# A change to a kernel

A Trainium2 kernel in raw Bass. Each change is traced through the code before it is run; then its result is given, and at the end why.

## The inputs

From the reference program:

~~~python
kernel_name = 'mk_seq_preln_d2_jaxref_r4_c357a1'
~~~

The reference program's inputs, by name, type and shape:

~~~text
L0_attn_x: float32 [4, 1024, 256]
L0_attn_Wp: float32 [256, 256]
L0_attn_bp: float32 [256]
L0_attn_Wq: float32 [256, 256]
L0_attn_bq: float32 [256]
L0_attn_Wk: float32 [256, 256]
L0_attn_bk: float32 [256]
L0_attn_Wv: float32 [256, 256]
L0_attn_bv: float32 [256]
L0_attn_Wo: float32 [256, 256]
L0_attn_bo: float32 [256]
L0_ffn_router_w: float32 [256, 8]
L0_ffn_router_b: float32 [8]
L0_ffn_expert_up: float32 [8, 1024, 256]
L0_ffn_expert_down: float32 [8, 256, 1024]
L1_attn_Wq: float32 [1024, 256]
L1_attn_Wk: float32 [1024, 256]
L1_attn_Wv: float32 [1024, 256]
L1_attn_Wa: float32 [1024, 256]
L1_attn_ba: float32 [1024]
L1_attn_Wb: float32 [16, 256]
L1_attn_bb: float32 [16]
L1_attn_Wg: float32 [16, 256]
L1_attn_bg: float32 [16]
L1_attn_WaR: float32 [1024, 256]
L1_attn_baR: float32 [1024]
L1_attn_Wo: float32 [256, 1024]
L1_attn_ln_w: float32 [256]
L1_attn_ln_b: float32 [256]
L1_ffn_w_gate: float32 [704, 256]
L1_ffn_w_up: float32 [704, 256]
L1_ffn_w_down: float32 [256, 704]
~~~

## The kernel

This version passes the check below. Parts that the changes do not touch are left out, as marked.

~~~python
from contextlib import ExitStack
import numpy as np
import concourse.bass as bass
from concourse import mybir
ALU = mybir.AluOpType
ACT = mybir.ActivationFunctionType
F32 = mybir.dt.float32
BF16 = mybir.dt.bfloat16
U32 = mybir.dt.uint32
AX = mybir.AxisListType.X
P = 128
D = 256
KD = D // P
# ... lines 14 to 24 left out
    def link(self, ins, apart=False):
# ... lines 26 to 41 left out
    def psum(self, name, cols=512):
# ... lines 43 to 57 left out
def attention_and_experts(nc, consts, wf, I):
    w, T, E, F = consts["experts"]
    x_in, wa, B, S, H = consts["attention"]
    DH = D // H
# ... lines 62 to 69 left out
    FB = F // P
    HB = FB // 2
# ... lines 72 to 80 left out
    with ExitStack() as stack:
# ... lines 82 to 139 left out
        oT_psum = m.sem("oT_psum"); oT_ready = m.sem("oT_ready"); xb_ready = m.sem("xb_ready"); proj_psum = m.sem("proj_psum")
# ... lines 141 to 159 left out
        def need(eng, sem, at):
            if at > 0:
                eng.wait_ge(sem, at)
        @block.sync
        def _(sp):
# ... lines 165 to 216 left out
            def load_raw(k):
                src, rows_, cols, _, _ = items[k]
                if k >= 2:
                    sp.wait_ge(w_read, k - 1)
                sp.dma_start(raw[0:rows_, k % 2, 0:cols], src).then_inc(raw_loaded[k % 2], 16)
# ... lines 222 to 304 left out
        def _(dve):
# ... lines 306 to 370 left out
            def result(n):
                need(dve, proj_psum, n + 1)
                need(dve, xb_ready, n + 1)
                need(dve, stored[n % 4], 32 * (n // 4))
                need(dve, z2_ready, 2 * ST * (n // 2 - 1))
                for u, j in enumerate(tiles_of(n)):
                    ins = tt(y[:, (n // 2) % 2, 2 * (n % 2) + u, :], ps_o[:, u * D:(u + 1) * D], x_of(n, j), ALU.add)
                ins.then_inc(y_ready, 1)
# ... lines 379 to 485 left out
            def ratios(k):
                _, n, cols, _, _ = items[k]
# ... lines 488 to 496 left out
            def levels(k):
                _, n, cols, _, _ = items[k]
# ... lines 499 to 505 left out
                tt(blocks(qw[0:n, 0:cols]), blocks(l), scl[0:n, 0:nb_].unsqueeze(2).to_broadcast([n, nb_, FP4_BLOCK]), ALU.mult).then_inc(w_rounded, 1)
# ... lines 507 to 515 left out
        def _(act):
# ... lines 517 to 530 left out
            def turned_out(n):
                need(act, oT_psum, n + 1)
                need(act, proj_psum, n - 1)
                nc.scalar.copy(oT[:, n % 2], ps_oT[:].rearrange("p (k u t) -> p k u t", k=KD, u=2)).then_inc(oT_ready, 1)
# ... lines 535 to 540 left out
            def turned_rows(g, half):
                need(act, zT2_psum, 2 * g + half + 1)
                need(act, logit_psum, g)
                nc.scalar.copy(zT2[:, :, 2 * half:2 * half + 2, :], ps_r[:].rearrange("p (k u t) -> p k u t", k=KD, u=2)).then_inc(zT2_ready, 1)
# ... lines 545 to 570 left out
            def gelu(n, j):
# ... lines 572 to 574 left out
                nc.scalar.activation(hT[:, n % 2, j * HB:(j + 1) * HB, :], ps_up[j].rearrange("p (f t) -> p f t", t=P), ACT.Gelu).then_inc(h_ready, 1)
            def turned_weights(k):
                _, rows_, cols, j, r = items[k]
# ... lines 578 to 599 left out
        def _(pe):
            mm, turn = nc.tensor.matmul, nc.tensor.transpose
# ... lines 602 to 669 left out
            def ranks(g):
# ... lines 671 to 674 left out
                mm(ps_k, ones[:], before[:, b, 0:ST, :].rearrange("p s e -> p (s e)"), start=False, stop=True).then_inc(rank_psum, 1)
# ... lines 676 to 696 left out
            mm(ps_cnt, ones[:], before[:, (GROUPS - 1) % 2, ST, :], start=True, stop=True).then_inc(count_psum, 1)
# ... lines 698 to 732 left out
            def turn_weights(k):
                _, rows_, cols, _, _ = items[k]
# ... lines 735 to 758 left out
C = 32
HG = 4
def delta_consts():
# ... lines 762 to 770 left out
    half = (row[:, None] // 64 == np.arange(2)[None, :]).astype(np.float32)
# ... lines 772 to 778 left out
def chunked_delta(nc, consts):
    w, x_out, B, S, H, DH = consts["delta"]
    DI = H * DH
    NHP = H // 2
    NCH = S // C
    NG = H // HG
    HJ = HG // 2
    GW = HG * DH
    PL = C + 1
    HB = NHP // 2
    GU = ((0, 3), (3, 6), (6, 8))
    with ExitStack() as stack:
        x_in = consts["moe_out"]
        m = Scope(nc, stack, "da")
        ident = m.sb("ident", [P, P]); mhalf = m.sb("mhalf", [P, 1]); cum = m.sb("cum", [P, B * PL]); sel = m.sb("sel", [P, 2]); mask = m.sb("mask", [P, 10 * C])
        _, early_loaded = consts["early"]
        wx, wo = consts["early_tiles"]
        wbg = m.sb("wbg", [P, KD, 2 * H])
        ba = m.sb("ba", [P, 2, DI]); bbg = m.sb("bbg", [P, 2 * H]); lnw = m.sb("lnw", [P, KD]); lnb = m.sb("lnb", [P, KD])
        x = m.sb("x", [P, D]); z = m.sb("z", [P, D]); xz = m.sb("xz", [P, D]); xn = m.sb("xn", [P, D]); xnT = m.sb("xnT", [P, 2, KD, P]); y = m.sb("y", [P, D])
        st = m.sb("st", [P, 2, 6]); mv = m.sb("mv", [P, 2, 2]); ve = m.sb("ve", [P, 2]); rstd = m.sb("rstd", [P, 2])
        sp = m.sb("sp", [P, 2, DI]); KT = m.sb("KT", [P, NHP, P]); QT = m.sb("QT", [P, NHP, P]); v = m.sb("v", [P, DI])
        eG = m.sb("eG", [P, 2, NHP * B * PL]); eGn = m.sb("eGn", [P, 2, NHP * B * PL])
        FSl = m.sb("FSl", [P, HB, 3, P]); FSh = m.sb("FSh", [P, 2, HB, 3, P]); FRl = m.sb("FRl", [P, HB, 2, P]); FRh = m.sb("FRh", [P, 2, HB, 2, P])
        KmT = m.sb("KmT", [P, 2, NHP, P]); Km = m.sb("Km", [P, NG, 2, HJ, P])
        gm = m.sb("gm", [P, 2, NG, 2, 10 * C]); TT = m.sb("TT", [P, C, C])
        M = m.sb("M", [P, 2, NHP, B, DH]); decay = m.sb("decay", [P, 2, 2, NHP, B]); prev_end = m.sb("prev_end", [P, 2, NHP, B])
        W = m.sb("W", [P, 2, 2, HJ, DH]); t1 = m.sb("t1", [P, 2, HJ, DH])
        U = m.sb("U", [P, 2, 2, HJ, DH]); Ub = m.sb("Ub", [P, 2, HJ, B, DH]); o = m.sb("o", [P, 2, GW]); oT = m.sb("oT", [P, NHP, P])
        bg = m.sb("bg", [P, 2 * H]); nsig = m.sb("nsig", [P, 2 * H]); ssm = m.sb("ssm", [P, H]); kinv = m.sb("kinv", [P, H]); k2 = m.sb("k2", [P, H])
        norm = m.sb("norm", [P, 2, H]); cc = m.sb("cc", [P, C]); ncT = m.sb("ncT", [P, C])
        A = m.psum("A", 1024); Bp = m.psum("B", 1024); Cp = m.psum("C"); unit = m.psum("unit", 1536)
        names = ("ready loaded x_loaded var_ready rstd_ready z_ready xz_ready xz_stored xn_ready xT_psum xT_ready a_psum a_ready sp_ready k_psum k_ready q_psum q_ready "
                 "bg_psum bg_ready bge_ready n_psum n_ready sig_ready scal_ready v_psum v_ready vn_ready g_psum g_ready prod_ready decay_ready e_done km_psum km_ready gram_psum gram_done "
                 "tt_ready chain pool_chain cleared w_psum w_ready u_psum u_ready ub_ready p_psum wr_ready ds_psum s_updated dr_psum r_updated "
                 "o_psum o_ready scaled rows_read oT_psum oT_ready out_psum out_ready added").split()
        (ready, loaded, x_loaded, var_ready, rstd_ready, z_ready, xz_ready, xz_stored, xn_ready, xT_psum, xT_ready, a_psum, a_ready, sp_ready, k_psum, k_ready, q_psum, q_ready,
         bg_psum, bg_ready, bge_ready, n_psum, n_ready, sig_ready, scal_ready, v_psum, v_ready, vn_ready, g_psum, g_ready, prod_ready, decay_ready, e_done, km_psum, km_ready, gram_psum, gram_done,
         tt_ready, chain, pool_chain, cleared, w_psum, w_ready, u_psum, u_ready, ub_ready, p_psum, wr_ready, ds_psum, s_updated, dr_psum, r_updated,
         o_psum, o_ready, scaled, rows_read, oT_psum, oT_ready, out_psum, out_ready, added) = [m.sem(n) for n in names]
        sq = eG[:, 1, 0:DI].rearrange("p (h t) -> p h t", t=P)
        un = unit[:].rearrange("p (u c) -> p u c", u=3)
        X = eGn[:, 1, 0:C * C]
        tmp = z[:]
        Xm = X.rearrange("p (t s) -> p t s", t=C)
# ... lines 824 to 833 stand in the diff
        by_head = lambda a: a.rearrange("p (j q e) -> p q j e", q=2, e=DH)
        perm = lambda a: a.rearrange("p (g j q) -> p g q j", j=HJ, q=2)
        wu = A[:].rearrange("p (q k j e) -> p q k j e", q=2, k=4, j=HJ)
        po = Bp[:].rearrange("p (q k j e) -> p q k j e", q=2, k=4, j=HJ)
        of_group = lambda a, g: a.rearrange("p (q j) -> p q j", j=HJ).unsqueeze(3).to_broadcast([P, 2, HJ, DH])
        rows_of = lambda b: slice(b * C, (b + 1) * C)
        feat = lambda q_: slice(DH * q_, DH * (q_ + 1))
        heads = [(b, q_, j) for j in range(HJ) for q_ in range(2) for b in range(B)]
        FSof = lambda par, hp: FSl[:, hp] if hp < HB else FSh[:, par, hp - HB]
        FRof = lambda par, hp: FRl[:, hp] if hp < HB else FRh[:, par, hp - HB]
        once = lambda i, g: i * NG + (g + 1)
        chunk_rows = lambda a, i, b: a[i * C + b * S:i * C + b * S + C, :]
        LOADS, READY = 7, 6
        def need(eng, sem, at):
            if at > 0:
                eng.wait_ge(sem, at)
        def every_period(period):
            for i in range(-1, NCH):
                period(i, i % 2)
        def exists(n):
            return n < NCH
        def flags(i):
            return i >= 0, i + 1 < NCH, i + 2 < NCH, i >= 1
        block = stack.enter_context(nc.Block())
        @block.sync
        def _(sp_):
            rows_ = lambda a: a.partition_broadcast(P)
            def load_x(i):
                for b in range(B):
                    sp_.dma_start(x[b * C:(b + 1) * C, :], chunk_rows(x_in, i, b)).then_inc(x_loaded, 16)
# ... lines 864 to 866 left out
            first = [(mhalf[:], consts["mhalf"]), (ident[:], consts["ident"]),
                     *[(dst[:, kk:kk + 1], w[name][kk * P:(kk + 1) * P].unsqueeze(1)) for dst, name in ((lnw, "ln_w"), (lnb, "ln_b")) for kk in range(KD)]]
# ... lines 869 to 875 left out
            def residual(n):
                need(sp_, xz_ready, n + 1)
                for b in range(B):
                    sp_.dma_start(chunk_rows(x_out, n, b), xz[b * C:(b + 1) * C, :]).then_inc(xz_stored, 16)
            def period(i, par):
                state, prepare, norm, put = flags(i)
# ... lines 882 to 890 left out
        def _(pool):
# ... lines 892 to 900 left out
            def scaled_values(i, par, g):
# ... lines 902 to 904 left out
                nc.gpsimd.tensor_tensor(vg, vg, of_group(norm[:, par, g * HG:(g + 1) * HG], g), ALU.mult).then_inc(vn_ready, 1)
# ... lines 906 to 924 left out
            def put_out(i):
                need(pool, out_ready, i + 1)
                need(pool, xz_stored, i * (16 * B) + 16 * B)
                for b in range(B):
                    pool.dma_start(chunk_rows(x_out, i, b), y[b * C:(b + 1) * C, :], accum_op=ALU.add).then_inc(added, 16)
            def period(i, par):
                state, prepare, norm, put = flags(i)
# ... lines 932 to 953 left out
        def _(dve):
# ... lines 955 to 977 left out
            def add_bias(n, u):
                need(dve, a_psum, n * 4 + u + 1)
                cols = slice((u % 2) * 512, (u % 2 + 1) * 512)
                tt(sp[:, u // 2, cols], un[:, RATE_BANK[u]], ba[:, u // 2, cols], ALU.add).then_inc(a_ready, 1)
            def gates(n):
                need(dve, bg_psum, n + 1)
                tt(bg[:], un[:, 0, 0:2 * H], bbg[:], ALU.add).then_inc(bg_ready, 1)
# ... lines 985 to 987 left out
            def norms_of_keys(n):
                need(dve, n_psum, n + 1)
                nc.vector.tensor_scalar(ssm[:], un[:, 1, 0:H], 1e-24, None, ALU.max).then_inc(n_ready, 1)
# ... lines 991 to 1015 left out
            def gram_out(n, par, g):
                need(dve, gram_psum, once(n, GRAMS.index(g)))
                lo, hi = BANKS[GRAMS.index(g)]
                tt(gm[:, par, g], un[:, lo:hi + 1, 0:10 * C], mask[:].unsqueeze(1).to_broadcast([P, 2, 10 * C]), ALU.mult).then_inc(gram_done, 1)
            def triangle_in(n, par):
# ... lines 1021 to 1026 left out
                c.link(nc.vector.memset(X[:, 0:C * C:C + 1], 1.0))
            def substitute(s0, s1):
                for s in range(s0, s1):
                    below = C - 1 - s
                    t = tmp[:, 0:below * s].rearrange("p (t s) -> p t s", s=s)
                    c.link(tt(t, Xm[:, s + 1:C, s:s + 1].to_broadcast([P, below, s]), Xm[:, s:s + 1, 0:s].to_broadcast([P, below, s]), ALU.mult))
                    c.link(tt(Xm[:, s + 1:C, 0:s], Xm[:, s + 1:C, 0:s], t, ALU.add))
            def triangle_out(n):
                c.link(tt(Xm, Xm, ncT[:].unsqueeze(1).to_broadcast([P, C, C]), ALU.mult))
                need(dve, u_psum, n * (2 * NG))
                nc.vector.transpose(TT[:].rearrange("p r t -> p t r"), Xm).then_inc(tt_ready, 1)
            def state_rows(i, g):
                need(dve, w_psum, once(i, g))
                need(dve, vn_ready, once(i, g))
                tt(W[:, 0], wu[:, :, 0], by_head(v[:, g * GW:(g + 1) * GW]), ALU.subtract).then_inc(w_ready, 1)
            def clipped(i, par, g):
                need(dve, p_psum, once(i, g))
                bound = of_group(norm[:, par, g * HG:(g + 1) * HG], g)
                c.link(tt(t1[:], by_head(v[:, g * GW:(g + 1) * GW]), po[:, :, 0], ALU.subtract))
                c.link(tt(t1[:], t1[:], bound, ALU.min))
                c.link(nc.vector.scalar_tensor_tensor(t1[:], bound, -1.0, t1[:], ALU.mult, ALU.max))
                tt(W[:, 1], wu[:, :, 1], t1[:], ALU.subtract).then_inc(wr_ready, 1)
            def update(i, g, rec):
                need(dve, (ds_psum, dr_psum)[rec], once(i, g))
                st_ = M[:, rec, 2 * g:2 * g + 2].rearrange("p a b c -> p (a b c)")
                tt(st_, Cp[:], st_, ALU.add).then_inc((s_updated, r_updated)[rec], 1)
            def period(i, par):
                state, prepare, norm, put = flags(i)
                n, pn = i + 1, 1 - par
                if state:
                    state_rows(i, 0)
                if norm:
                    norm_first(i + 2)
                if prepare:
# ... lines 1061 to 1071 stand in the diff
                if prepare:
                    gates(n)
# ... lines 1074 to 1089 stand in the diff
                    update(i, 1, 0)
                if norm:
                    add_bias(i + 2, 1)
                if prepare:
                    gram_out(n, pn, 3)
                    decays(pn, 0)
# ... lines 1096 to 1110 stand in the diff
                    update(i, 2, 0)
# ... lines 1112 to 1138 stand in the diff
            dve.wait_ge(loaded, 16 * LOADS)
            for u in range(4):
                add_bias(0, u)
            every_period(period)
        @block.scalar
        def _(act):
            def copy_xT(n, par):
                need(act, xT_psum, n + 1)
                for kk in range(KD):
                    ins = nc.scalar.activation(xnT[:, par, kk, :], un[:, 1, kk * P:(kk + 1) * P], ACT.Identity, bias=lnb[:, kk:kk + 1], scale=lnw[:, kk:kk + 1])
                ins.then_inc(xT_ready, 1)
            def rate_exp(n, u):
                need(act, a_ready, n * 4 + u + 1)
                a = sp[:, u // 2, (u % 2) * 512:(u % 2 + 1) * 512]
                nc.scalar.activation(a, a, ACT.Exp, scale=-1.0).then_inc(e_done, 1)
            def rate_log(n, rec):
                need(act, e_done, n * 4 + 2 * rec + 2)
                nc.scalar.activation(sp[:, rec], sp[:, rec], ACT.Ln, bias=1.0).then_inc(sp_ready, 1)
            def keys(n, half):
                need(act, decay_ready, n)
                need(act, k_psum, n * 2 + half + 1)
                bank = un[:, 1 + half]
                dst = KT[:, half * HB:(half + 1) * HB]
                nc.scalar.copy(dst, bank.rearrange("p (h t) -> p h t", t=P))
                nc.scalar.activation(sq[:, half * HB:(half + 1) * HB], bank.rearrange("p (h t) -> p h t", t=P), ACT.Square).then_inc(k_ready, 1)
            def queries(n, half):
                need(act, q_psum, n * 2 + half + 1)
                nc.scalar.copy(QT[:, half * HB:(half + 1) * HB], un[:, 1 + half].rearrange("p (h t) -> p h t", t=P)).then_inc(q_ready, 1)
            def values(n, half):
                need(act, v_psum, n * 2 + half + 1)
                nc.scalar.copy(v[:, half * 512:(half + 1) * 512], un[:, 1]).then_inc(v_ready, 1)
# ... lines 1170 to 1172 left out
            def growth(n, rec, part):
# ... lines 1174 to 1176 left out
                cols = slice(h0 * B * PL, h1 * B * PL)
                src = un[:, part, 0:(h1 - h0) * B * PL]
                nc.scalar.activation(eG[:, rec, cols], src, ACT.Exp)
                nc.scalar.activation(eGn[:, rec, cols], src, ACT.Exp, scale=-1.0).then_inc(g_ready, 1)
            def turned_keys(n, g):
                need(act, km_psum, once(n, g))
                nc.scalar.copy(Km[:, g].rearrange("p r j t -> p (r j t)"), un[:, KEY_BANK[g]]).then_inc(km_ready, 1)
            def solved(i, g, rec):
                need(act, u_psum, i * (2 * NG) + 2 * g + rec + 1)
                nc.scalar.copy(U[:, rec], wu[:, :, 2 + rec]).then_inc(u_ready, 1)
                need(act, u_ready, i * (2 * NG) + 2 * g + rec + 1)
                if rec == 0:
                    need(act, dr_psum, i * NG + g)
                else:
                    need(act, ds_psum, once(i, g))
                for b in range(B):
                    ins = nc.scalar.copy(Ub[rows_of(b), :, :, b, :], U[rows_of(b), rec])
                ins.then_inc(ub_ready, 1)
            def outputs(i, g):
                need(act, o_psum, once(i, g))
                nc.scalar.copy(by_head(o[:, g % 2, :]), po[:, :, 1]).then_inc(o_ready, 1)
            def turned_outputs(i, g):
                need(act, oT_psum, once(i, g))
                bank = un[:, OUT_BANK[g]]
                nc.scalar.copy(oT[:, 2 * g:2 * g + 2, :], bank[:, 0:2 * P].rearrange("p (h t) -> p h t", t=P)).then_inc(oT_ready, 1)
            def result(i):
                need(act, out_psum, i + 1)
                need(act, added, i * (16 * B))
                nc.scalar.copy(y[:], un[:, 0, 0:D]).then_inc(out_ready, 1)
            def period(i, par):
                state, prepare, norm, put = flags(i)
                n, pn = i + 1, 1 - par
                if prepare:
                    for part in GROWN[0]:
                        growth(n, 0, part)
                if put:
                    turned_outputs(i - 1, 3)
                if prepare:
                    keys(n, 0)
                    keys(n, 1)
                if state:
# ... lines 1218 to 1226 stand in the diff
                if prepare:
                    gate_exp(n)
                    growth(n, 1, 2)
                    growth(n, 1, 1)
                if state:
                    solved(i, 0, 1)
                    outputs(i, 0)
                if prepare:
                    growth(n, 1, 0)
                if norm:
                    copy_xT(i + 2, par)
                if state:
                    solved(i, 1, 0)
                if norm:
# ... lines 1241 to 1279 stand in the diff
            nc.scalar.preload_act_table_set("natural_log_exp_and_others")
            act.wait_ge(cleared, 1)
            copy_xT(0, 0)
            for u in range(4):
                rate_exp(0, u)
            rate_log(0, 0)
            rate_log(0, 1)
            every_period(period)
            turned_outputs(NCH - 1, 3)
            result(NCH - 1)
        @block.tensor
        def _(pe):
            mm = nc.tensor.matmul
            def turn_x(n):
                need(pe, xn_ready, n + 1)
                need(pe, g_ready, (n - 1) * 6 + 5)
# ... lines 1296 to 1316 stand in the diff
                        col = (half * HB + hp) * P
                        ins = mm(bank[:, hp * P:(hp + 1) * P], wx[:, kk, j, col:col + P], xnT[:, par, kk, :], start=(kk == 0), stop=(kk == KD - 1))
                return ins
            def keys(n, par, half):
                need(pe, g_ready, n * 6 + 2 + half)
                turned(un[:, 1 + half], par, 2, half).then_inc(k_psum, 1)
# ... lines 1323 to 1354 stand in the diff
                    if part == 0:
                        need(pe, a_ready, n * 4 + 4)
                        need(pe, km_ready, (n - 1) * NG + 2)
                    elif part == 1:
                        need(pe, v_ready, n * 2)
                    else:
                        need(pe, km_ready, (n - 1) * NG + 3)
                elif part == 0:
                    need(pe, bg_ready, n + 1)
                elif part == 1:
                    need(pe, n_ready, n + 1)
                else:
                    need(pe, q_ready, n * 2 + 2)
                h0, h1 = GU[part]
                bank = un[:, part]
                for hp in range(h0, h1):
                    ins = mm(bank[:, (hp - h0) * B * PL:(hp - h0 + 1) * B * PL], sp[:, rec, hp * P:(hp + 1) * P], cum[:], start=True, stop=True)
                ins.then_inc(g_psum, 1)
            def gram(n, par, g):
# ... lines 1374 to 1378 left out
                else:
                    need(pe, gram_done, once(n, k - 1))
                    if k == 1:
                        need(pe, g_ready, n * 6 + 6)
                    if k < 3 and exists(n + 1):
                        need(pe, a_ready, (n + 1) * 4 + k)
                for rec in range(2):
                    for b, q_, j in heads:
                        f, hp, rw = feat(q_), g * HJ + j, rows_of(b)
                        F, kinds, first = (FSof, 3, 0) if rec == 0 else (FRof, 2, HJ * C)
                        out = un[rw, (lo, hi)[q_], 0:kinds * 4 * C].rearrange("p (k c) -> p k c", k=kinds)[:, :, first + j * C:first + (j + 1) * C]
                        ins = mm(out, KmT[f, rec, hp, rw], F(par, hp)[f, :, rw], start=True, stop=True)
                ins.then_inc(gram_psum, 1)
# ... lines 1392 to 1409 stand in the diff
                    for j in range(HJ):
                        ins = nc.tensor.transpose(bank[:, (rec * HJ + j) * P:(rec * HJ + j + 1) * P], KmT[:, rec, g * HJ + j, :], ident[:])
                ins.then_inc(km_psum, 1)
            def state_rows(i, par, g):
                need(pe, scaled, once(i, g))
                need(pe, u_ready, i * (2 * NG) + 2 * g)
                for rec in range(2):
                    for b, q_, j in heads:
                        f, hp, rw = feat(q_), g * HJ + j, rows_of(b)
                        F = (FSof, FRof)[rec](par, hp)
                        ins = mm(wu[rw, q_, rec, j], F[f, 0, rw], M[f, rec, hp, b, :], start=True, stop=True)
                ins.then_inc(w_psum, 1)
            def state_predicted(i, par, g):
                need(pe, o_ready, i * NG + g)
                for b, q_, j in heads:
                    f, hp, rw = feat(q_), g * HJ + j, rows_of(b)
                    mm(po[rw, q_, 0, j], FSof(par, hp)[f, 1, rw], M[f, 0, hp, b, :], start=(j == 0), stop=False, skip_group_check=True)
            def state_outputs(i, par, g):
                for b, q_, j in heads:
                    f, hp, rw = feat(q_), g * HJ + j, rows_of(b)
                    mm(po[rw, q_, 1, j], FSof(par, hp)[f, 2, rw], M[f, 0, hp, b, :], start=False, stop=False, skip_group_check=True)
                    ins = mm(po[rw, q_, 1, j], FRof(par, hp)[f, 1, rw], M[f, 1, hp, b, :], start=False, stop=False, skip_group_check=True)
                if g == 1:
                    ins.then_inc(rows_read, 1)
            def solve(i, g, rec):
                need(pe, (w_ready, wr_ready)[rec], once(i, g))
                if g == 0 and rec == 0:
                    need(pe, tt_ready, i + 1)
                for b, q_, j in heads:
                    rw = rows_of(b)
                    ins = mm(wu[rw, q_, 2 + rec, j], TT[rw, of_solve(g, q_, rec, j), :], W[rw, rec, q_, j], start=True, stop=True)
                ins.then_inc(u_psum, 1)
            def inner_predicted(i, par, g):
                need(pe, u_ready, i * (2 * NG) + 2 * g + 1)
# ... lines 1444 to 1447 left out
            def inner_outputs(i, par, g, rec):
                if rec == 1:
                    need(pe, u_ready, i * (2 * NG) + 2 * g + 2)
                first = (8, 6)[rec]
                for b, q_, j in heads:
                    rw = rows_of(b)
                    ins = mm(po[rw, q_, 1, j], gm[rw, par, g, q_, (first + j) * C:(first + 1 + j) * C], U[rw, rec, q_, j], start=False, stop=(rec == 1), skip_group_check=True)
                if rec == 1:
                    ins.then_inc(o_psum, 1)
            def state_update(i, g, rec):
                need(pe, ub_ready, i * (2 * NG) + 2 * g + rec + 1)
                need(pe, km_ready, once(i, g))
                if rec == 0:
                    need(pe, r_updated, i * NG + g)
                else:
                    need(pe, s_updated, once(i, g))
                for q_ in range(2):
                    for j in range(HJ):
                        ins = mm(Cp[feat(q_), j * B * DH:(j + 1) * B * DH], Km[:, g, rec, j, DH * q_:DH * (q_ + 1)],
                                 Ub[:, q_, j].rearrange("p b e -> p (b e)"), start=True, stop=True)
                ins.then_inc((ds_psum, dr_psum)[rec], 1)
            def turned_outputs(i, g):
                bank = un[:, OUT_BANK[g]]
                need(pe, o_ready, once(i, g))
                if g == 3:
                    if exists(i + 2):
                        need(pe, g_ready, (i + 2) * 6 + 1)
                    elif exists(i + 1):
                        need(pe, km_ready, once(i + 1, 1))
                    else:
                        need(pe, out_ready, i)
                elif g > 0:
                    need(pe, oT_ready, once(i, g - 1))
                elif exists(i + 1):
                    need(pe, gram_done, once(i + 1, 3))
                else:
                    need(pe, km_ready, once(i, 2))
# ... lines 1485 to 1497 stand in the diff
                if prepare:
                    for part in GROWN[0]:
                        growth(n, 0, part)
                if put:
                    turned_outputs(i - 1, 3)
                if prepare:
                    keys(n, pn, 0)
                    keys(n, pn, 1)
                if state:
# ... lines 1507 to 1523 stand in the diff
                    growth(n, 1, 2)
                    growth(n, 1, 1)
                if state:
                    solve(i, 0, 1)
                    inner_outputs(i, par, 0, 0)
                if prepare:
# ... lines 1530 to 1581 stand in the diff
                    turned_keys(n, 0)
                if state:
                    state_update(i, 2, 1)
# ... lines 1585 to 1608 stand in the diff
                    state_predicted(n, pn, 0)
            pe.wait_ge(ready, 16 * READY)
# ... lines 1611 to 1621 stand in the diff
        DI, NHP = H * DH, H * DH // P
        held = Scope(nc, stack, "early")
        early = held.sb("buffer", [P, 24 * D + 24 * (D + 2)])
        wx = early[:, 0:KD * 5 * DI].rearrange("p (k j n) -> p k j n", k=KD, j=5)
        wo = early[:, KD * 5 * DI:KD * 5 * DI + NHP * D].rearrange("p (k d) -> p k d", d=D)
        consts["early"] = (early, held.sem("loaded"))
        consts["early_tiles"] = (wx, wo)
        consts["early_loads"] = [(wx[:, :, j], lw[n].rearrange("(k p) n -> p k n", p=P)) for j, n in enumerate(("WaT", "WaRT", "WkT", "WqT", "WvT"))]
        consts["early_loads"].append((wo, lw["WoT"].rearrange("(k p) n -> p k n", p=P)))
# ... lines 1631 to 1639 left out
    with ExitStack() as stack:
# ... lines 1641 to 1695 left out
        def _(dve):
# ... lines 1697 to 1712 left out
            def norm(t):
# ... lines 1714 to 1749 left out
            def result(n):
                t, u = divmod(n, UN)
                dve.wait_ge(y_psum, n + 1)
                if t > 0:
                    dve.wait_ge(stored[u], 16 * t)
                nc.vector.tensor_tensor(y[:, u, :], ps_y[:, 0:D], x[:, t % XB, u, :], ALU.add).then_inc(y_ready, 1)
# ... lines 1756 to 1853 left out
def build(nc, a, out):
    B, S, _ = _OUT
# ... lines 1856 to 1891 left out
~~~

## The check

Each version is built for the chip and then run in the instruction-level simulator with its race detector on. The run must end, and the outputs must be finite and agree with the reference within bounds. A version can fail by a data race, a semaphore race, a deadlock, NaN or inf, wrong values, a read of memory that it has not written, or a refusal by the build. The simulator fills memory that was never written with NaN and refuses most reads of bytes that still belong to an earlier tile.

## Change 1, to the kernel above

~~~diff
--- before.py
+++ after.py
@@ -824,10 +824,10 @@
         KK = lambda par: gm[:, par, :, :, 0:4 * C].rearrange("p g q (r t) -> p t (g q) r", t=C)
         by_rest = lambda a: a.rearrange("p t (u r) -> p t u r", r=4)
         of_solve = lambda g, q_, rec, j: g * 8 + q_ * 4 + rec * 2 + j
-        RATE_BANK = (0, 2, 0, 1)
+        RATE_BANK = (0, 2, 0, 0)
         GROWN = ((0, 1, 2), (2, 1, 0))
         OUT_BANK = (2, 2, 2, 0)
-        KEY_BANK = (0, 0, 2, 0)
+        KEY_BANK = (1, 0, 2, 0)
         BANKS, GRAMS = ((1, 2), (0, 1), (1, 2), (1, 2)), (2, 3, 0, 1)
         places = lambda a, rec: a[:, rec, :].rearrange("p (h b l) -> p h b l", h=NHP, b=B)
         tokens = lambda a: a.rearrange("p h (b t) -> p h b t", b=B)
@@ -1061,11 +1061,10 @@
                     products(n, pn, 0, 1)
                 if norm:
                     norm_second(i + 2)
+                if prepare:
+                    norms_of_keys(n)
                 if state:
                     clipped(i, par, 0)
-                if prepare:
-                    norms_of_keys(n)
-                if state:
                     update(i, 0, 0)
                 if norm:
                     norm_last(i + 2)
@@ -1074,16 +1073,14 @@
                     products(n, pn, 1, 1)
                 if state:
                     state_rows(i, 1)
+                    update(i, 0, 1)
                 if prepare:
                     products(n, pn, 0, 0)
-                if state:
-                    update(i, 0, 1)
+                    gram_out(n, pn, 2)
+                if state:
+                    clipped(i, par, 1)
                 if norm:
                     add_bias(i + 2, 0)
-                if prepare:
-                    gram_out(n, pn, 2)
-                if state:
-                    clipped(i, par, 1)
                 if prepare:
                     products(n, pn, 1, 0)
                 if state:
@@ -1096,15 +1093,10 @@
                     decays(pn, 1)
                 if state:
                     state_rows(i, 2)
+                    update(i, 1, 1)
                 if prepare:
                     gram_out(n, pn, 0)
-                if state:
-                    update(i, 1, 1)
-                if prepare:
                     gram_out(n, pn, 1)
-                if norm:
-                    add_bias(i + 2, 2)
-                if prepare:
                     triangle_in(n, pn)
                 if state:
                     clipped(i, par, 2)
@@ -1112,27 +1104,28 @@
                 if prepare:
                     substitute(1, 6)
                 if norm:
+                    add_bias(i + 2, 2)
+                if prepare:
+                    substitute(6, 7)
+                if state:
+                    state_rows(i, 3)
+                if prepare:
+                    substitute(7, 9)
+                if state:
+                    update(i, 2, 1)
+                if prepare:
+                    substitute(9, 12)
+                if state:
+                    clipped(i, par, 3)
+                if norm:
                     add_bias(i + 2, 3)
-                if prepare:
-                    substitute(6, 8)
-                if state:
-                    state_rows(i, 3)
-                if prepare:
-                    substitute(8, 10)
-                if state:
-                    update(i, 2, 1)
-                if prepare:
-                    substitute(10, 15)
-                if state:
-                    clipped(i, par, 3)
+                if state:
                     update(i, 3, 0)
                 if prepare:
-                    substitute(15, 22)
+                    substitute(12, C - 1)
+                    triangle_out(n)
                 if state:
                     update(i, 3, 1)
-                if prepare:
-                    substitute(22, C - 1)
-                    triangle_out(n)
             norm_first(0)
             norm_second(0)
             norm_last(0)
@@ -1218,9 +1211,6 @@
                     turned_keys(i, 3)
                 if prepare:
                     queries(n, 0)
-                if put:
-                    result(i - 1)
-                if prepare:
                     queries(n, 1)
                 if state:
                     solved(i, 0, 0)
@@ -1241,39 +1231,39 @@
                     rate_exp(i + 2, 0)
                 if state:
                     solved(i, 1, 1)
+                    outputs(i, 1)
                 if norm:
                     rate_exp(i + 2, 1)
-                if state:
-                    outputs(i, 1)
-                if norm:
                     rate_log(i + 2, 0)
                 if state:
                     solved(i, 2, 0)
-                if norm:
-                    rate_exp(i + 2, 2)
+                if put:
+                    result(i - 1)
                 if state:
                     turned_outputs(i, 0)
                     solved(i, 2, 1)
                     turned_outputs(i, 1)
                     outputs(i, 2)
-                if norm:
-                    rate_exp(i + 2, 3)
                 if prepare:
                     turned_keys(n, 0)
+                if norm:
+                    rate_exp(i + 2, 2)
                 if state:
                     solved(i, 3, 0)
                     turned_outputs(i, 2)
                 if norm:
-                    rate_log(i + 2, 1)
+                    rate_exp(i + 2, 3)
+                if state:
+                    solved(i, 3, 1)
                 if prepare:
                     values(n, 0)
                     turned_keys(n, 1)
                 if state:
-                    solved(i, 3, 1)
+                    outputs(i, 3)
                 if prepare:
                     turned_keys(n, 2)
-                if state:
-                    outputs(i, 3)
+                if norm:
+                    rate_log(i + 2, 1)
                 if prepare:
                     values(n, 1)
             act.wait_ge(ready, 16 * READY)
@@ -1296,21 +1286,20 @@
                 for kk in range(KD):
                     ins = nc.tensor.transpose(un[:, 1, kk * P:(kk + 1) * P], xn[:, kk * P:(kk + 1) * P], ident[:])
                 ins.then_inc(xT_psum, 1)
-            def rates(n, par, u):
-                if u == 0:
+            def rates(n, par, u, kk):
+                if kk == 0 and u == 0:
                     need(pe, xT_ready, n + 1)
                     need(pe, g_ready, (n - 1) * 6 + 6)
-                elif u == 1:
+                elif kk == 0 and u == 1:
                     need(pe, gram_done, once(n - 1, 0))
-                elif u == 2:
-                    need(pe, a_ready, n * 4 + 1)
+                elif kk == 0:
+                    need(pe, a_ready, n * 4 + (1, 3)[u - 2])
                     need(pe, gram_done, once(n - 1, 1))
-                else:
-                    need(pe, gram_done, once(n - 1, 3))
+                    need(pe, out_ready, n - 2)
                 bank, cols = un[:, RATE_BANK[u]], slice((u % 2) * 512, (u % 2 + 1) * 512)
-                for kk in range(KD):
-                    ins = mm(bank, xnT[:, par, kk, :], wx[:, kk, u // 2, cols], start=(kk == 0), stop=(kk == KD - 1))
-                ins.then_inc(a_psum, 1)
+                ins = mm(bank, xnT[:, par, kk, :], wx[:, kk, u // 2, cols], start=(kk == 0), stop=(kk == KD - 1))
+                if kk == KD - 1:
+                    ins.then_inc(a_psum, 1)
             def turned(bank, par, j, half):
                 for hp in range(HB):
                     for kk in range(KD):
@@ -1323,32 +1312,30 @@
             def queries(n, par, half):
                 need(pe, k_ready, n * 2 + half + 1)
                 turned(un[:, 1 + half], par, 3, half).then_inc(q_psum, 1)
-            def values(n, par, half):
-                if half == 0:
-                    if exists(n + 1):
-                        need(pe, a_ready, (n + 1) * 4 + 4)
-                    else:
-                        need(pe, gram_done, once(n, 3))
+            def values(n, par, half, kk):
+                if kk == 0 and half == 0:
+                    need(pe, km_ready, once(n, 0))
                     need(pe, wr_ready, (n - 1) * NG + 2)
-                else:
+                elif kk == 0:
                     need(pe, v_ready, n * 2 + 1)
                     need(pe, wr_ready, (n - 1) * NG + 4)
-                for kk in range(KD):
-                    ins = mm(un[:, 1], xnT[:, par, kk, :], wx[:, kk, 4, half * 512:(half + 1) * 512], start=(kk == 0), stop=(kk == KD - 1))
-                ins.then_inc(v_psum, 1)
+                ins = mm(un[:, 1], xnT[:, par, kk, :], wx[:, kk, 4, half * 512:(half + 1) * 512], start=(kk == 0), stop=(kk == KD - 1))
+                if kk == KD - 1:
+                    ins.then_inc(v_psum, 1)
             def gates(n, par):
                 need(pe, km_ready, (n - 1) * NG + 4)
                 need(pe, g_ready, n * 6 + 1)
-                need(pe, out_ready, n - 1)
                 for kk in range(KD):
                     ins = mm(un[:, 0, 0:2 * H], xnT[:, par, kk, :], wbg[:, kk, :], start=(kk == 0), stop=(kk == KD - 1))
                 ins.then_inc(bg_psum, 1)
-            def norms_of_keys(n):
-                need(pe, q_ready, n * 2 + 1)
-                need(pe, k_ready, n * 2 + 2)
-                for hp in range(NHP):
+            def norms_of_keys(n, half):
+                if half == 0:
+                    need(pe, q_ready, n * 2 + 1)
+                    need(pe, k_ready, n * 2 + 2)
+                for hp in range(half * HB, (half + 1) * HB):
                     ins = mm(un[:, 1, 2 * hp:2 * hp + 2], sq[:, hp, :], sel[:], start=True, stop=True)
-                ins.then_inc(n_psum, 1)
+                if half == 1:
+                    ins.then_inc(n_psum, 1)
             def growth(n, rec, part):
                 need(pe, sp_ready, n * 2 + rec + 1)
                 if rec == 0:
@@ -1392,18 +1379,18 @@
             def turned_keys(n, g):
                 bank = un[:, KEY_BANK[g]]
                 if g == 0:
-                    need(pe, gram_done, once(n, 1))
+                    need(pe, gram_done, once(n, 3))
+                elif g == 1:
                     if exists(n + 1):
-                        need(pe, a_ready, (n + 1) * 4 + 3)
-                elif g == 3:
+                        need(pe, a_ready, (n + 1) * 4 + 4)
+                    need(pe, out_ready, n - 1)
+                elif g == 2:
+                    need(pe, gram_done, once(n, 3))
+                    need(pe, oT_ready, once(n - 1, 2))
+                else:
                     need(pe, oT_ready, n * NG)
                     if exists(n + 1):
                         need(pe, g_ready, (n + 1) * 6 + 1)
-                elif g == 1:
-                    need(pe, km_ready, once(n, 0))
-                else:
-                    need(pe, gram_done, once(n, 3))
-                    need(pe, oT_ready, once(n - 1, 2))
                 need(pe, ds_psum, (n - 1) * NG + g + 1)
                 need(pe, dr_psum, (n - 1) * NG + g + 1)
                 for rec in range(2):
@@ -1485,13 +1472,17 @@
                 for j in range(HJ):
                     ins = nc.tensor.transpose(bank[:, j * P:(j + 1) * P], o[:, g % 2, j * P:(j + 1) * P], ident[:])
                 ins.then_inc(oT_psum, 1)
-            def result(i):
-                need(pe, oT_ready, (i + 1) * NG)
-                if exists(i + 1):
-                    need(pe, km_ready, once(i + 1, 3))
-                for hp in range(NHP):
+            def result(i, part):
+                if part == 0:
+                    need(pe, oT_ready, (i + 1) * NG)
+                    if exists(i + 2):
+                        need(pe, gram_done, once(i + 2, 1))
+                    elif exists(i + 1):
+                        need(pe, km_ready, once(i + 1, 3))
+                for hp in (2 * part, 2 * part + 1):
                     ins = mm(un[:, 0, 0:D], oT[:, hp, :], wo[:, hp, :], start=(hp == 0), stop=(hp == NHP - 1))
-                ins.then_inc(out_psum, 1)
+                if part == 3:
+                    ins.then_inc(out_psum, 1)
             def period(i, par):
                 state, prepare, norm, put = flags(i)
                 n, pn = i + 1, 1 - par
@@ -1507,17 +1498,17 @@
                     turned_keys(i, 3)
                 if prepare:
                     queries(n, pn, 0)
-                if put:
-                    result(i - 1)
-                if prepare:
                     queries(n, pn, 1)
                 if state:
                     solve(i, 0, 0)
+                if prepare:
+                    norms_of_keys(n, 0)
+                if state:
                     state_outputs(i, par, 0)
+                if prepare:
+                    norms_of_keys(n, 1)
+                if state:
                     inner_predicted(i, par, 0)
-                if prepare:
-                    norms_of_keys(n)
-                if state:
                     state_update(i, 0, 0)
                 if prepare:
                     gates(n, pn)
@@ -1530,52 +1521,67 @@
                     growth(n, 1, 0)
                 if state:
                     inner_outputs(i, par, 0, 1)
+                if norm:
+                    turn_x(i + 2)
+                if state:
                     state_rows(i, par, 1)
-                if norm:
-                    turn_x(i + 2)
-                if state:
+                    state_update(i, 0, 1)
                     state_predicted(i, par, 1)
                     state_outputs(i, par, 1)
+                if norm:
+                    rates(i + 2, par, 0, 0)
+                if state:
                     solve(i, 1, 0)
-                    state_update(i, 0, 1)
-                if norm:
-                    rates(i + 2, par, 0)
+                if norm:
+                    rates(i + 2, par, 0, 1)
                 if prepare:
                     gram(n, pn, 2)
                 if state:
                     inner_predicted(i, par, 1)
                     state_update(i, 1, 0)
                 if norm:
-                    rates(i + 2, par, 1)
+                    rates(i + 2, par, 1, 0)
                 if state:
                     solve(i, 1, 1)
                     inner_outputs(i, par, 1, 0)
+                if norm:
+                    rates(i + 2, par, 1, 1)
                 if prepare:
                     gram(n, pn, 3)
                 if state:
                     inner_outputs(i, par, 1, 1)
+                    state_update(i, 1, 1)
                     state_rows(i, par, 2)
+                if put:
+                    result(i - 1, 0)
                 if prepare:
                     gram(n, pn, 0)
-                if state:
-                    state_update(i, 1, 1)
+                if put:
+                    result(i - 1, 1)
+                if state:
                     state_predicted(i, par, 2)
                 if prepare:
                     gram(n, pn, 1)
-                if norm:
-                    rates(i + 2, par, 2)
+                if put:
+                    result(i - 1, 2)
                 if state:
                     solve(i, 2, 0)
                     state_outputs(i, par, 2)
+                if put:
+                    result(i - 1, 3)
+                if state:
                     inner_predicted(i, par, 2)
                     state_update(i, 2, 0)
                     turned_outputs(i, 0)
                 if norm:
-                    rates(i + 2, par, 3)
+                    rates(i + 2, par, 2, 0)
                 if state:
                     solve(i, 2, 1)
                     inner_outputs(i, par, 2, 0)
                     turned_outputs(i, 1)
+                if norm:
+                    rates(i + 2, par, 2, 1)
+                if state:
                     inner_outputs(i, par, 2, 1)
                     state_rows(i, par, 3)
                 if prepare:
@@ -1585,24 +1591,30 @@
                     state_predicted(i, par, 3)
                     solve(i, 3, 0)
                     state_outputs(i, par, 3)
+                if norm:
+                    rates(i + 2, par, 3, 0)
+                if state:
                     turned_outputs(i, 2)
                     inner_predicted(i, par, 3)
-                if prepare:
-                    values(n, pn, 0)
+                if norm:
+                    rates(i + 2, par, 3, 1)
                 if state:
                     state_update(i, 3, 0)
                 if prepare:
-                    turned_keys(n, 1)
+                    values(n, pn, 0, 0)
                 if state:
                     solve(i, 3, 1)
                     inner_outputs(i, par, 3, 0)
                 if prepare:
+                    values(n, pn, 0, 1)
+                    turned_keys(n, 1)
+                if state:
+                    inner_outputs(i, par, 3, 1)
+                if prepare:
+                    state_rows(n, pn, 0)
                     turned_keys(n, 2)
-                if state:
-                    inner_outputs(i, par, 3, 1)
-                if prepare:
-                    state_rows(n, pn, 0)
-                    values(n, pn, 1)
+                    values(n, pn, 1, 0)
+                    values(n, pn, 1, 1)
                 if state:
                     state_update(i, 3, 1)
                 if prepare:
@@ -1611,11 +1623,13 @@
             turn_x(0)
             pe.wait_ge(early_loaded, 16 * len(consts["early_loads"]))
             for u in range(4):
-                rates(0, 0, u)
+                for kk in range(KD):
+                    rates(0, 0, u, kk)
             pe.wait_ge(loaded, 16 * LOADS)
             every_period(period)
             turned_outputs(NCH - 1, 3)
-            result(NCH - 1)
+            for part in range(4):
+                result(NCH - 1, part)
 def fp4_feed_forward(nc, x_in, consts, w, x_out, T, I):
     with ExitStack() as stack:
         lw, _, _, _, H, DH = consts["delta"]
~~~

### Trace

1. Hunks in order.
 - Tables: `RATE_BANK` sends rate 3 from bank 1 to bank 0 of `un`; `KEY_BANK[0]` goes from 0 to 1.
 - Vector queue: `norms_of_keys`, `update`, `gram_out`, `clipped`, `add_bias` and the `substitute` cuts are reordered.
 - Scalar queue: `result(i-1)` moves behind `solved(i,2,0)`; `rate_exp`, `rate_log`, `outputs` and `values` shift.
 - Tensor helpers: `rates`, `values`, `norms_of_keys` and `result` are split into parts; waits change in `rates`, `values`, `gates`, `turned_keys` and `result`.
 - Tensor queue: the calls are reordered and the start-up and tail loops adapted. No new buffer.

2. Bank 0 over a middle period, i=2 (n=3, rates for 4, result of 1). The writers in order are `growth(3,0,0)`, `turned_outputs(1,3)`, `turned_keys(2,3)`, `gates(3)`, `growth(3,1,0)`, rate 0, `gram(3,3)`, `result(1)`, rates 2 and 3, `turned_keys(3,1)`. Is each drained first? `gates` lost `out_ready, n - 1` = 2. The previous period's rate 2 for chunk 3 waits `out_ready, n - 2` = 1, which covers result 0; result 1 has not yet been written. `gates` still waits `km_ready` 12 for `turned_keys(2,3)`. The removed wait guarded a write that now comes later.

3. `result(1,0)` waits `gram_done, once(3,1)` = 14, the drain of the second gram in banks 0 and 1. That gram had waited `a_ready` 17, so rate 0 is drained too. Between parts 0 and 3 the tensor queue writes `gram(3,0)` and `gram(3,1)`, both in banks 1 and 2. Only hp=0 has start, so no other start clears the sum in bank 0. Rate 2 of chunk 4 waits `out_ready` 2, exactly result 1. Rate 3 waits `a_ready` 4*4+3=19, the drain of rate 2. `turned_keys(3,1)` waits `a_ready` 20 and `out_ready` 2. The next `growth(4,0,0)` waits `a_ready` 20 and `km_ready` 3*4+2=14. Bank 0 is closed all round.

4. Bank 1: `keys`, `queries(…,0)`, both halves of `norms_of_keys`, `growth(n,1,1)`, `turn_x`, grams, `turned_keys(n,0)`, `values`. The first half of the norms keeps both waits, and the second follows on the same queue. `turn_x` waits the fifth `g_ready`. `turned_keys(n,0)` waits all four `gram_done`; `values(n,0)` waits `km_ready, once(n,0)`; half 1 waits `v_ready` n*2+1. The next growth part 1 waits `v_ready` n*2. The dropped `a_ready` +4 of `values` belonged to rate 3 in bank 1, which has left.

5. Bank 2: rate 1 waits `gram_done` of gram k=0; gram k=2 waits `a_ready` +2; `turned_outputs(i,0)` waits the fourth `gram_done`; `turned_keys(n,2)` waits `oT_ready, once(n-1,2)`. Growth part 2 waits `km_ready` +3, in emission order 0,1,2. Nothing is left open there.

6. Do interleaved accumulations break? Rate 0 kk=0 and kk=1 enclose `solve(i,1,0)` in A. Rate 1 encloses solve and `inner_outputs` in A and Bp. Rate 2 encloses `turned_outputs(i,1)` in bank 2, and rate 3 `turned_outputs(i,2)` in bank 2. `values(…,0)` in bank 1 encloses only A and Bp work. The Trainium skill's PSUM page says the first matmul clears bits over its own 2 KiB bank and written quadrants, so the other banks leave these sums alone.

7. SBUF reuse. `result(i-1)` now reads `oT` late; the scalar copy of `turned_outputs(i,0)` rewrites `oT[:,0:2]` after `oT_psum`, raised by a transpose issued behind `result(i-1,3)`. The TensorE page of the Trainium skill says matmuls complete in program order, so the reads are over. `o[:, g%2]` is guarded alike: `o_psum` of group 2 follows transpose 0, and that of group 3 follows transpose 1. `U` of group g+1 follows `inner_outputs(i,g,1)` on PE.

8. Moved `state_update(i,0,1)`: it waits `ub_ready` i*8+2 and `s_updated` i*4+1, so Cp is free. `update(i,0,1)` rewrites M head pairs 0 and 1, while the following `state_outputs(i,1)` reads head pairs 2 and 3. `state_update(i,1,0)` then waits `r_updated` i*4+1, given before `products(n,0,0)` on Vector. `Ub` for group 1 waits `dr_psum` i*4+1, already issued.

9. Cycles, mid period. Vector `gram_out(n,2)` needs gram 2, whose printed later dependencies do not include `clipped(i,1)`. Vector `add_bias(…,0)` then precedes `gram_out(n,3)`, and `gram(n,3)` needs `a_ready` +1. `clipped(i,1)` needs `inner_predicted(i,1)`, which needs `solved(i,1,0)`; scalar reaches it after `copy_xT`. `update(i,1,0)` precedes `add_bias(…,1)`, matching PE. `clipped(i,2)` and `update(i,2,0)` precede `add_bias(…,2)`; PE issues `state_update(i,2,0)` before rate 2. No loop appears.

10. Cycles, end of period. PE issues all of rate 2 before `state_rows(i,3)`; Vector has `add_bias(…,2)` before `state_rows(i,3)`. PE rate 3 then waits for that bias. `add_bias(…,3)` follows `clipped(i,3)`, whose `p_psum` comes before rate 3's kk=1. Scalar runs `turned_keys(n,0)`, `rate_exp` 2, `solved(i,3,0)`, `turned_outputs(i,2)`, `rate_exp` 3, `solved(i,3,1)`, `values`, `turned_keys(n,1)`, `outputs(i,3)`; PE supplies each in compatible order. `a_ready` and `e_done` keep order 0 to 3.

11. Edges. At i=-1 there is no state or put, and `out_ready` bounds are negative. At start-up rate 3 waits `a_ready` 3, raised by Vector after `loaded`, a wait that rate 2 already depended on. At i=NCH-2, without rates, `turned_keys(n,1)` waits `out_ready` n-1, which covers `result(i-1)`. At i=NCH-1 `result(i-1,0)` waits `km_ready, once(NCH-1,3)`, and the tail transpose waits `out_ready` NCH-1. The last `result` runs parts 0 to 3 and raises `out_psum` once.

12. Could the Pool queue close a loop? `put_out(i-1)` waits `out_ready` i, now raised mid-period after grams that may need Pool products. The Pool period's call order is left out, as are the k=0 waits of `gram`; no printed line places `put_out` before a needed Pool job. `turn_x` before `state_rows(i,1)` has the same gap for `xn_ready`.

13. The riskiest new access is `result(i-1)` spread over bank 0 among grams and rates. It is closed in front by `need(pe, gram_done, once(i + 2, 1))` and behind by `need(pe, out_ready, n - 2)`. Remaining doubt is a deadlock through the unseen Pool order. The forecast is a pass.

Verdict before the run: it passes the check (chance of passing: 77 in 100).

### Result

The version passed the check. It also gave the right result on a Trainium2 chip.

## Why change 1 passed

A near version failed with a data race:

~~~text
PsumBankConflict: PSUM bank conflict (core 0): PE WRITE(da_unit) and the earlier Activation READ(da_unit) both use PSUM bank 5, partitions 0-31, and nothing orders them: the earlier instruction is Activation instruction #445 and engine PE is only synchronized with Activation instructions through #444.
Prior Instruction I-24133 : ACT TensorCopy wait:S[da_km_psum]>=2 out=[dt.float32@da_Km_set+512:[[2048, 128], [1, 512]]] in=[dt.float32@da_unit_set:[[1536, 128], [1, 512]]]  update:S[da_km_ready]++1
[cut]
~~~

From that version to this one:

~~~diff
--- before.py
+++ after.py
@@ -1258,9 +1258,9 @@
                 if prepare:
                     values(n, 0)
+                    turned_keys(n, 1)
+                if state:
+                    outputs(i, 3)
+                if prepare:
                     turned_keys(n, 2)
-                if state:
-                    outputs(i, 3)
-                if prepare:
-                    turned_keys(n, 1)
                 if norm:
                     rate_log(i + 2, 1)
@@ -1608,10 +1608,10 @@
                 if prepare:
                     values(n, pn, 0, 1)
+                    turned_keys(n, 1)
+                if state:
+                    inner_outputs(i, par, 3, 1)
+                if prepare:
+                    state_rows(n, pn, 0)
                     turned_keys(n, 2)
-                if state:
-                    inner_outputs(i, par, 3, 1)
-                if prepare:
-                    state_rows(n, pn, 0)
-                    turned_keys(n, 1)
                     values(n, pn, 1, 0)
                     values(n, pn, 1, 1)
~~~

The deciding rule comes from the code: `km_ready` counts copies, and each threshold that does not wait for all four copies of a chunk assumes which groups' keys are copied first.

The place most easily broken is bank 0 of `unit`, between the copy of `turned_keys(n, 1)` and the next `growth(n+1, 0, 0)`. The latter guards bank 0 with `need(pe, km_ready, (n - 1) * NG + 2)`, which for chunk 1 is `km_ready` 2. In this version the second increment for chunk 0 comes from group 1, whose `KEY_BANK` entry is 0, so the wait covers that read.

The near version issued groups 0, 2, 1 on both queues. Value 2 was then raised by group 2's copy, out of bank 2, while group 1's copy came third. The message names that read: `wait:S[da_km_psum]>=2`, output `da_Km_set+512` (group 1, since a group holds 512 elements per partition), and PSUM bank 5, which is `unit` bank 0. PE was ordered through #444, likely group 2's copy, but not through #445. The PE writer is cut from the message; it is likely the first matmul of `growth(1, 0, 0)`.

Hunks 1 and 2 restore the order 0, 1, 2. The kernel before change 1 had that order too, so the same threshold protected it.

The trace in hindsight. The forecast was right. Step 3 decided it: `growth(4,0,0)` waits `a_ready` 20 and `km_ready` 3*4+2=14, and step 10 lists the scalar copies with `turned_keys(n,1)` right behind `values`. Step 5 states the emission order 0, 1, 2 on which the threshold of growth part 0 rests, though bank 0's reliance on it is not spelled out. Step 12 leaves the Pool call order and the `k=0` waits of `gram` open, and step 9 also touches waits in left-out lines. The result settles those deadlock doubts for the tested runs on simulator and chip.

To carry over. When calls that raise a shared counting semaphore are reordered, recount for every numeric wait that guards a PSUM bank which call now supplies that value, and check that it is the one that drained the PSUM bank about to be written, or one behind it on the same engine.
